# A change to a kernel

A Trainium2 kernel in raw Bass. Each change is traced through the code before it is run; then its result is given, and at the end why.

## The reference

~~~python
import numpy as np
import jax
import jax.numpy as jnp
def _softmax(x, axis=-1):
    return jax.nn.softmax(x, axis=axis)
def _gelu(x):
    return jax.nn.gelu(x, approximate=True)
def _silu(x):
    return jax.nn.silu(x)
def _sigmoid(x):
    return jax.nn.sigmoid(x)
def _layernorm(x, axis=-1, eps=1e-05):
    m = jnp.mean(x, axis=axis, keepdims=True)
    v = jnp.var(x, axis=axis, keepdims=True)
    return (x - m) / jnp.sqrt(v + eps)
def _scatter_add(tgt, idx, src, axis=0):
    return tgt.at[idx].add(src)
def _segment_sum(src, seg, n):
    return jax.ops.segment_sum(src, seg, n)
kernel_name = 'mk_adj_resnorm_d1_adj_r2_c579a3'
def setup_inputs(seed: int=0):
    np.random.seed(seed)
    _w = jnp.asarray
    def _rec_inputs():
        import jax
        import jax.numpy as jnp
        _gk = jax.random.key(seed)
        x = -0.0002928 + 1 * jax.random.normal(jax.random.fold_in(_gk, 1), (4096, 256), jnp.float32)
        _a = jax.random.bernoulli(jax.random.fold_in(_gk, 2), 0.00195312, (4096, 4096))
        _a = jnp.logical_or(_a, jnp.swapaxes(_a, -1, -2))
        _a = jnp.logical_or(_a, jnp.eye(4096, dtype=bool))
        _af = _a.astype(jnp.float32)
        _af = _af * jax.random.uniform(jax.random.fold_in(_gk, 3), (4096, 4096), jnp.float32, 0.05, 5.41998)
        adj = _af
        return (x, adj)
    x, adj = _rec_inputs()
    def _L0_gnn_setup():
        import jax, jax.numpy as jnp
        import numpy as np
        N = 4096
        D = 256
        EPS = 1e-12
        key = jax.random.key(seed)
        k1, k2 = jax.random.split(key)
        cur = jax.random.normal(k1, (N, D), dtype=jnp.float32)
        incidence_m = jax.random.normal(k2, (N, N), dtype=jnp.float32)
        return {'cur': cur, 'incidence_m': incidence_m}
    _L0_gnn_all = _L0_gnn_setup()
    _L0_gnn_in = {k: v for k, v in _L0_gnn_all.items() if k in ()}
    del _L0_gnn_all
    return {'x': x, 'adj': adj}
def reference(x, adj):
    import jax
    import jax.numpy as jnp
    def _L0_gnn_ref(cur, incidence_m):
        import jax, jax.numpy as jnp
        import numpy as np
        N = 4096
        D = 256
        EPS = 1e-12
        mask = incidence_m > 0
        head = jax.lax.stop_gradient(mask.astype(incidence_m.dtype))
        head = head / jnp.maximum(jnp.sqrt(jnp.sum(head * head, axis=-1, keepdims=True)), EPS)
        inc = incidence_m + head
        edge_fea = inc @ cur
        edge_degree = jnp.sum(inc, axis=-1, keepdims=True)
        return edge_fea / edge_degree
    x = _layernorm(x + _L0_gnn_ref(x, adj), axis=-1)
    return x
_drawn_inputs = setup_inputs
def setup_inputs(seed=0):
    import zlib
    import numpy as np
    out = dict(_drawn_inputs(seed))
    spreads = {}
    factors = {}
    for name, (base, spread) in spreads.items():
        noise = np.random.default_rng([zlib.crc32(name.encode()), seed]).standard_normal(out[name].shape)
        drawn = base * np.exp(spread * noise) if base else spread * noise
        out[name] = jnp.asarray(drawn.astype(out[name].dtype))
    for name, factor in factors.items():
        out[name] = (out[name] * factor).astype(out[name].dtype)
    return out
~~~

## The kernel

This version passes the check below. Lines that stand in the diff are not repeated here, as marked.

~~~python
import concourse.bass as bass
from concourse import mybir
from contextlib import ExitStack
def gnn_resnorm_kernel(nc: bass.Bass, x: bass.AP, adj: bass.AP, out: bass.AP):
    fp32 = mybir.dt.float32
    fp32r = mybir.dt.float32r
    bf16 = mybir.dt.bfloat16
    ALU = mybir.AluOpType
    ACT = mybir.ActivationFunctionType
    P = 128
    N, D = x.shape
    TILES = N // P
    SQ = 32
    G = P // SQ
    COLS = N // G
    B = COLS // SQ
    NATIVE = 6
    SPLIT = B - NATIVE
    EPS = 1e-5
    SIGN_SCALE = 2.0 ** 60
    SIGN_BIAS = -2.0 ** -90
    FOUR_DMAS = 16 * G
    PORT_ORDER = [0, 2, 1, 3]
    adj_v = adj.rearrange("(t q r) (g c) -> t g r q c", q=G, r=SQ, g=G)
    x_v = x.rearrange("(g b j) d -> g j b d", g=G, j=SQ)
    x_rows = x.rearrange("(t p) d -> t p d", p=P)
    out_rows = out.rearrange("(t p) d -> t p d", p=P)
    ctx = ExitStack()
    with ctx:
        def sb(name, shape, dt):
            return ctx.enter_context(nc.sbuf_tensor(name, shape, dt))
        def pb(name, shape, dt):
            return ctx.enter_context(nc.psum_tensor(name, shape, dt))
        def sem(name):
            return ctx.enter_context(nc.semaphore(name))
        raw = sb("raw", [P, 2, G, COLS], fp32)
        inc = sb("inc", [P, G, COLS], fp32)
        incT = sb("incT", [P, 2, B, G, SQ], fp32)
        x_split = sb("x_split", [P, SPLIT, 2, D], fp32r)
        x_native = sb("x_native", [P, NATIVE, D], fp32)
        inc_split0 = sb("inc_split0", [P, 2, SPLIT, G, SQ], fp32r)
        with nc.sbuf_tensor("x_stage", [P, SPLIT, D], fp32) as x_stage:
            pass
        inc_split1 = sb("inc_split1", [P, 2, SPLIT, G, SQ], fp32r)
        inc_split = [inc_split0, inc_split1]
        rows = sb("rows", [P, 7, D], fp32)
        xres = rows[:, 0:2, :]
        y_main = rows[:, 2, :]
        y = rows[:, 3:5, :]
        result = rows[:, 5:7, :]
        sign_out = sb("sign_out", [P, COLS], bf16)
        part_sums = sb("part_sums", [P, 2, 2, G], fp32)
        count = sb("count", [P, 2, G], fp32)
        norm = sb("norm", [P, 2, G], fp32)
        half = sb("half", [P, G], fp32)
        minus_half = sb("minus_half", [P, 1], fp32)
        sign_bias = sb("sign_bias", [P, 1], fp32)
        table_load = sb("table_load", [P, 1], fp32)
        quad_sum = sb("quad_sum", [P, P], fp32)
        own_quarter = sb("own_quarter", [P, G], fp32)
        deg_pick = sb("deg_pick", [P, G], fp32)
        deg = sb("deg", [P, 1], fp32)
        rdeg = sb("rdeg", [P, 1], fp32)
        stats = sb("stats", [P, 6], fp32)
        stats_seen = sb("stats_seen", [P, 1], fp32)
        mean_var = sb("mean_var", [P, 2, 2], fp32)
        var_eps = sb("var_eps", [P, 2], fp32)
        rstd = sb("rstd", [P, 2], fp32)
# ... lines 69 to 88 stand in the diff
        scaled_ready = sem("scaled_ready")
        inc_ready = sem("inc_ready")
        incT_ready = sem("incT_ready")
        hi_by_act = sem("hi_by_act")
        hi_by_pool = sem("hi_by_pool")
        lo_by_pool = sem("lo_by_pool")
        native_done = sem("native_done")
        hi_used = sem("hi_used")
        edge_ready = sem("edge_ready")
        dve_step = sem("dve_step")
        y_ready = sem("y_ready")
        var_ready = sem("var_ready")
        rstd_ready = sem("rstd_ready")
        result_ready = sem("result_ready")
        stored = [sem(f"stored{s}") for s in range(2)]
        block = ctx.enter_context(nc.Block())
# ... lines 105 to 112 stand in the diff
            return x_split[:, X_AT[c]:X_AT[c + 1], h, :]
        def x_staged(c):
            return x_stage[:, X_AT[c]:X_AT[c + 1], :]
        def hi_of(s, q):
            return inc_split[s][:, 0, :, q, :]
        def lo_of(s, q):
            return inc_split[s][:, 1, :, q, :]
        def steps_to(t):
            return 5 * t - FIRST_SPLIT if t >= FIRST_SPLIT else 4 * t
        def load_piece(eng, t, s, k, g):
            eng.dma_start(raw[SQ * g:SQ * (g + 1), s, k, :], adj_v[t, g, :, k, :]).then_inc(raw_in[s][k], 16)
        @block.sync
        def _(sp):
            def load_quarter(t, s, k, reuse):
                if reuse:
                    sp.wait_ge(inc_ready, G * t - 2 * G + k + 1)
                for g in PORT_ORDER:
                    load_piece(sp, t, s, k, g)
            def load_residual(t, s, reuse):
                if reuse:
                    sp.wait_ge(y_ready, t - 1)
                sp.dma_start(xres[:, s, :], x_rows[t]).then_inc(xres_in[s], 16)
            def store(t, s):
                sp.wait_ge(result_ready, t + 1)
                sp.dma_start(out_rows[t], result[:, s, :]).then_inc(stored[s], 16)
            for k in range(G):
                for g in (0, 1):
                    load_piece(sp, 0, 0, k, g)
            for g in PORT_ORDER:
                sp.dma_start(x_native[SQ * g:SQ * (g + 1), :, :], x_v[g, :, SPLIT:B, :]).then_inc(x_native_in, 16)
            for k in range(G):
                load_quarter(1, 1, k, False)
            for c in range(4):
                for g in PORT_ORDER:
                    sp.dma_start(x_stage[SQ * g:SQ * (g + 1), X_AT[c]:X_AT[c + 1], :],
                                 x_v[g, :, X_AT[c]:X_AT[c + 1], :]).then_inc(x_in[c], 16)
            for s in range(2):
                load_residual(s, s, False)
            for s in range(2):
                for k in range(G):
                    load_quarter(2 + s, s, k, True)
            with sp.Fori(2, PAIRS) as u:
                for s in range(2):
                    t = 2 * u + s
                    for k in range(G):
                        load_quarter(t, s, k, True)
                    store(t - 4, s)
                    load_residual(t - 2, s, True)
            for s in range(2):
                store(TILES - 4 + s, s)
                load_residual(TILES - 2 + s, s, True)
            for s in range(2):
                store(TILES - 2 + s, s)
            for s in range(2):
# ... lines 167 to 186 stand in the diff
                if reuse and not staged:
# ... lines 188 to 206 stand in the diff
                if signs1:
                    scale_quarter(t + 1, 1 - s, 0)
                if signs2:
# ... lines 210 to 244 stand in the diff
            tile(TILES - 1, 1, PAIRS - 1, signs1=False, signs2=False)
        @block.gpsimd
        def _(pool):
            nc.gpsimd.memset(quad_sum[:, :], 0.0).then_inc(const_step, 1)
            nc.gpsimd.memset(half[:, :], 0.5)
            nc.gpsimd.memset(minus_half[:, :], -0.5)
            nc.gpsimd.memset(sign_bias[:, :], SIGN_BIAS)
            nc.gpsimd.memset(own_quarter[:, :], 0.0).then_inc(const_step, 1)
            pool.wait_ge(const_step, 2)
            for g in range(G):
                v = quad_sum[:, :].rearrange("p (g j) -> p g j", g=G)
                nc.gpsimd.affine_select(out=v, in_=v, compare_op=ALU.not_equal, fill=0.5, base=-SQ * g,
                                        pattern=[[0, G], [-1, SQ]], channel_multiplier=1).then_inc(const_step, 1)
                pool.wait_ge(const_step, 3 + g)
            for g in range(G):
# ... lines 260 to 266 stand in the diff
                nc.gpsimd.tensor_tensor(rstd[:, s:s + 1], var_eps[:, s:s + 1], minus_half[:, :],
                                        ALU.pow).then_inc(rstd_ready, 1)
            def low_quarter(t, s, q, reuse=False, behind=None):
                if reuse:
                    pool.wait_ge(edge_ready, t - 1)
                if behind is not None:
                    pool.wait_ge(incT_ready, G * t + behind + 1)
                t_split = t - FIRST_SPLIT
                if q in ACT_HI:
                    pool.wait_ge(hi_by_act, len(ACT_HI) * t_split + ACT_HI.index(q) + 1)
                else:
                    pool.wait_ge(hi_by_pool, len(POOL_HI) * t_split + POOL_HI.index(q) + 1)
                nc.gpsimd.tensor_tensor(lo_of(s, q), incT[:, s, 0:SPLIT, q, :], hi_of(s, q).bitcast(fp32),
                                        ALU.subtract).then_inc(lo_by_pool, 1)
# ... lines 281 to 313 stand in the diff
            tile(TILES - 2, 0)
            tile(TILES - 1, 1, more=False)
            for s in range(2):
                rstd_of(TILES - 2 + s, s)
        @block.vector
        def _(dve):
            def split_x_lo(c):
# ... lines 321 to 339 stand in the diff
                                               accum_out=part_sums[:, s, 0, q:q + 1]).then_inc(inc_ready, 1)
            def transpose_quarter(t, s, q, slot_split=True, reuse_slot=True):
                if q == 0:
                    if slot_split:
                        dve.wait_ge(lo_by_pool, G * (t - FIRST_SPLIT) - G)
                    elif reuse_slot:
                        dve.wait_ge(edge_ready, t - 1)
                    if slot_split:
                        dve.wait_ge(native_done, t - 1 - FIRST_SPLIT)
                dve.wait_ge(inc_ready, G * t + q + 1)
                nc.vector.transpose(incT[:, s, :, q, :],
                                    inc[:, q, :].rearrange("p (b j) -> p b j", j=SQ)).then_inc(incT_ready, 1)
            def residual(t, s, u, native=False):
                def step(ins):
# ... lines 354 to 360 stand in the diff
                after(1)
                step(nc.vector.reciprocal(rdeg[:, :], deg[:, :]))
                yield
                dve.wait_ge(edge_ready, t + 1)
                dve.wait_ge(xres_in[s], 16 * (u + 1))
                after(2)
                if native:
                    nc.vector.scalar_tensor_tensor(y[:, s, :], edge[s][:, 0:D], rdeg[:, :], xres[:, s, :],
                                                   ALU.mult, ALU.add).then_inc(y_ready, 1)
                else:
                    step(nc.vector.scalar_tensor_tensor(y_main[:, :], edge[s][:, D:2 * D], rdeg[:, :], xres[:, s, :],
                                                        ALU.mult, ALU.add))
                    yield
                    after(3)
                    nc.vector.scalar_tensor_tensor(y[:, s, :], edge[s][:, 0:D], rdeg[:, :], y_main[:, :],
                                                   ALU.mult, ALU.add).then_inc(y_ready, 1)
                yield
                dve.wait_ge(y_ready, t + 1)
                step(nc.vector.bn_stats(stats[:, :], y[:, s, :]))
                yield
                after(4)
                nc.vector.tensor_copy(stats_seen[:, :], stats[:, 0:1])
                step(nc.vector.bn_aggr(mean_var[:, s, :], stats[:, :]))
                yield
                after(5)
                nc.vector.tensor_scalar(var_eps[:, s:s + 1], mean_var[:, s, 1:2], EPS, None,
                                        ALU.add).then_inc(var_ready, 1)
                yield
            def normalise(t, s, u, reuse):
                dve.wait_ge(rstd_ready, t + 1)
                if reuse:
                    dve.wait_ge(stored[s], 16 * u)
                nc.vector.tensor_scalar(result[:, s, :], y[:, s, :], mean_var[:, s, 0:1], rstd[:, s:s + 1],
                                        ALU.subtract, ALU.mult).then_inc(result_ready, 1)
            def tile(t, s, u, native=False, slot_split=True, norm_before=True, reuse_result=True, more=True):
                steps = residual(t - 2, s, u - 1, native)
                inc_quarter(t, s, 0)
                next(steps, None)
                if norm_before:
                    normalise(t - 3, 1 - s, u - 2 + s, reuse_result)
                inc_quarter(t, s, 1)
                next(steps, None)
                transpose_quarter(t, s, 0, slot_split)
                next(steps, None)
                inc_quarter(t, s, 2)
                next(steps, None)
                if more:
                    count_of(t + 1, 1 - s)
                transpose_quarter(t, s, 1, slot_split)
                next(steps, None)
                inc_quarter(t, s, 3)
                next(steps, None)
# ... lines 413 to 439 stand in the diff
                tile(2 * u, 0, u)
                tile(2 * u + 1, 1, u)
            tile(TILES - 2, 0, PAIRS - 1)
            tile(TILES - 1, 1, PAIRS - 1, more=False)
            normalise(TILES - 3, 1, PAIRS - 2, True)
            for s in range(2):
                for _ in residual(TILES - 2 + s, s, PAIRS - 1):
                    pass
# ... lines 448 to 471 stand in the diff
            def native_matmul(s, b, x_of_b, start, stop):
                return nc.tensor.matmul(edge[s][:, 0:D], incT[:, s, b, :, :].rearrange("p q j -> p (q j)"), x_of_b,
                                        start=start, stop=stop)
            def native_tile(t, s, middle):
                pe.wait_ge(incT_ready, G * t + G)
                if t == 0:
                    pe.wait_ge(x_native_in, FOUR_DMAS)
                for n in range(NATIVE):
                    if n in middle:
                        middle[n]()
                    native_matmul(s, SPLIT + n, x_native[:, n, :], n == 0, False)
                for b in range(SPLIT):
                    if t == 0 and b in X_AT:
                        pe.wait_ge(x_in[X_AT.index(b)], FOUR_DMAS)
                    if NATIVE + b in middle:
# ... lines 487 to 508 stand in the diff
                                                start=False, stop=False)
# ... lines 510 to 535 stand in the diff
    import concourse.bacc as _bacc
    from concourse import mybir as _mybir
    from concourse.bass_utils import run_bass_kernel_spmd as _run
    nc = _bacc.Bacc("TRN2", target_bir_lowering=False, num_devices=1)
    arrays, args = {}, []
    for name in _INS:
        a = _np.ascontiguousarray(inputs[name])
        arrays[f"in_{name}_dram"] = a
        args.append(nc.dram_tensor(f"in_{name}_dram", a.shape, _mybir.dt.from_np(a.dtype), kind="ExternalInput").ap())
    shape = inputs["x"].shape
    args.append(nc.dram_tensor("out_0_dram", shape, _mybir.dt.float32, kind="ExternalOutput").ap())
    gnn_resnorm_kernel(nc, *args)
    r = _run(nc, [arrays], core_ids=[0])
    return r.results[0]["out_0_dram"]
~~~

## The check

Each version is built for the chip and then run in the instruction-level simulator with its race detector on. The run must end, and the outputs must be finite and agree with the reference within bounds. A version can fail by a data race, a semaphore race, a deadlock, NaN or inf, wrong values, a read of memory that it has not written, or a refusal by the build. The simulator fills memory that was never written with NaN and refuses most reads of bytes that still belong to an earlier tile.

## Change 1, to the kernel above

~~~diff
--- before.py
+++ after.py
@@ -69,20 +69,21 @@
         scaled = [pb(f"scaled{i}", [P, COLS], fp32) for i in range(2)]
         edge = [pb(f"edge{i}", [P, 512], fp32) for i in range(2)]
         sums = [pb(f"sums{i}", [P, 512], fp32) for i in range(2)]
-        first_sums = [sums[0], sums[1], edge[0], edge[1]]
+        early_sums = [[sums[0], sums[1], edge[0], edge[1]], [sums[0], sums[1], edge[1], sums[0]],
+                      [sums[1]] * 4, [sums[0]] * 4]
+        early_read = [[0, 0, 0, 0], [1, 2, 4, 5], [8, 9, 10, 11], [8, 13, 14, 15]]
         raw_in = [[sem(f"raw_in{s}{k}") for k in range(G)] for s in range(2)]
         x_in = [sem(f"x_in{i}") for i in range(4)]
         x_native_in = sem("x_native_in")
         x_hi_by_act = sem("x_hi_by_act")
-        x_lo_by_pool = sem("x_lo_by_pool")
         x_lo_by_dve = sem("x_lo_by_dve")
         xres_in = [sem(f"xres_in{s}") for s in range(2)]
         consts_ready = sem("consts_ready")
         const_step = sem("const_step")
         signs_ready = sem("signs_ready")
-        first_summed = sem("first_summed")
-        first_count = sem("first_count")
-        first_norm = sem("first_norm")
+        early_summed = sem("early_summed")
+        early_count = sem("early_count")
+        early_norm = sem("early_norm")
         summed = sem("summed")
         count_ready = sem("count_ready")
         norm_ready = sem("norm_ready")
@@ -105,8 +106,8 @@
         PAIRS = TILES // 2
         FIRST_SPLIT = 2
         X_AT = [0, 7, 14, 20, SPLIT]
-        X_LO_POOL = [0, 1]
-        X_LO_DVE = [2, 3]
+        X_PIECES = len(X_AT) - 1
+        EARLY = 4
         ACT_HI = [0, 3]
         POOL_HI = [1, 2]
         def x_part(c, h):
@@ -167,20 +168,22 @@
                 sp.wait_ge(stored[s], 16 * PAIRS)
         @block.scalar
         def _(act):
-            def sign_quarter(t, s, u, q, first=False, reuse=True):
+            def sign_quarter(t, s, u, q, first=False, reuse=True, early_reuse=False):
                 act.wait_ge(raw_in[s][q], (u + 1) * FOUR_DMAS)
                 if not first:
                     act.wait_ge(signs_ready, G * t + q)
-                if q == 0 and reuse:
-                    act.wait_ge(summed, t - 2)
+                if early_reuse:
+                    act.wait_ge(early_summed, G * (t - 2) + q + 1)
+                elif q == 0 and reuse:
+                    act.wait_ge(summed, t - 3)
                 nc.scalar.activation(sign_out[:, :], raw[:, s, q, :], ACT.Sign, scale=SIGN_SCALE,
                                      bias=sign_bias[:, 0:1], accum_out=part_sums[:, s, 1, q:q + 1]).then_inc(signs_ready, 1)
-            def scale_quarter(t, s, q, first=False):
-                if first:
-                    act.wait_ge(first_norm, q + 1)
+            def scale_quarter(t, s, q, early=False):
+                if early:
+                    act.wait_ge(early_norm, G * t + q + 1)
                 elif q == 0:
-                    act.wait_ge(norm_ready, t)
-                if not first or q >= 2:
+                    act.wait_ge(norm_ready, t - EARLY + 1)
+                if G * t + q - 1 > 0 if early else True:
                     act.wait_ge(inc_ready, G * t + q - 1)
                 nc.scalar.mul(scaled[q % 2][:, :], raw[:, s, q, :], norm[:, s, q:q + 1]).then_inc(scaled_ready, 1)
             def round_quarter(t, s, q, reuse=True, staged=False):
@@ -188,19 +191,18 @@
                     act.wait_ge(hi_used, t - 1 - FIRST_SPLIT)
                 if staged:
                     act.wait_ge(edge_ready, t - 1)
-                    act.wait_ge(x_lo_by_pool, len(X_LO_POOL))
-                    act.wait_ge(x_lo_by_dve, len(X_LO_DVE))
+                    act.wait_ge(x_lo_by_dve, X_PIECES)
                 act.wait_ge(incT_ready, G * t + q + 1)
                 nc.scalar.copy(hi_of(s, q), incT[:, s, 0:SPLIT, q, :]).then_inc(hi_by_act, 1)
             def split_x_hi(c):
                 act.wait_ge(x_in[c], FOUR_DMAS)
                 nc.scalar.copy(x_part(c, 0), x_staged(c)).then_inc(x_hi_by_act, 1)
-            def tile(t, s, u, signs1=True, signs2=True, reuse=True, staged=False):
+            def tile(t, s, u, signs1=True, signs2=True, early_reuse=False):
                 scale_quarter(t, s, 2)
                 if signs1:
-                    sign_quarter(t + 1, 1 - s, u + s, 2)
-                    sign_quarter(t + 1, 1 - s, u + s, 3)
-                round_quarter(t, s, 0, reuse, staged)
+                    sign_quarter(t + 1, 1 - s, u + s, 2, early_reuse=early_reuse)
+                    sign_quarter(t + 1, 1 - s, u + s, 3, early_reuse=early_reuse)
+                round_quarter(t, s, 0)
                 scale_quarter(t, s, 3)
                 if signs2:
                     sign_quarter(t + 2, s, u + 1, 0)
@@ -210,35 +212,63 @@
                     sign_quarter(t + 2, s, u + 1, 1)
                 if signs1:
                     scale_quarter(t + 1, 1 - s, 1)
-                round_quarter(t, s, 3, reuse, staged)
+                round_quarter(t, s, 3)
             for k in range(G):
                 for g in (2, 3):
                     load_piece(act, 0, 0, k, g)
             act.wait_ge(consts_ready, 1)
             nc.scalar.activation(table_load[:, :], sign_bias[:, :], ACT.Sign)
-            sign_quarter(0, 0, 0, 0, first=True, reuse=False)
-            sign_quarter(0, 0, 0, 1, reuse=False)
-            scale_quarter(0, 0, 0, first=True)
-            sign_quarter(0, 0, 0, 2, reuse=False)
-            scale_quarter(0, 0, 1, first=True)
-            sign_quarter(0, 0, 0, 3, reuse=False)
-            scale_quarter(0, 0, 2, first=True)
-            scale_quarter(0, 0, 3, first=True)
+            def sign_early(t, q):
+                sign_quarter(t, t % 2, t // 2, q, first=(t == 0 and q == 0), early_reuse=(t >= 2), reuse=False)
+            def scale_early(t, q):
+                scale_quarter(t, t % 2, q, early=True)
+            sign_early(0, 0)
+            sign_early(0, 1)
+            scale_early(0, 0)
+            sign_early(0, 2)
+            scale_early(0, 1)
+            sign_early(0, 3)
+            scale_early(0, 2)
+            scale_early(0, 3)
+            sign_early(1, 0)
+            sign_early(1, 1)
+            scale_early(1, 0)
+            sign_early(1, 2)
+            scale_early(1, 1)
+            sign_early(1, 3)
+            scale_early(1, 2)
+            scale_early(1, 3)
+            for c in range(X_PIECES):
+                split_x_hi(c)
+            sign_early(2, 0)
+            sign_early(2, 1)
+            scale_early(2, 0)
+            sign_early(2, 2)
+            scale_early(2, 1)
+            round_quarter(2, 0, 0, reuse=False)
+            sign_early(2, 3)
+            scale_early(2, 2)
+            sign_early(3, 0)
+            scale_early(2, 3)
+            sign_early(3, 1)
+            scale_early(3, 0)
+            sign_early(3, 2)
+            round_quarter(2, 0, 3, reuse=False)
+            scale_early(3, 1)
+            sign_early(3, 3)
+            scale_early(3, 2)
+            round_quarter(3, 1, 0, staged=True)
+            scale_early(3, 3)
             for q in range(G):
-                sign_quarter(1, 1, 0, q, reuse=False)
-            for q in range(G):
-                scale_quarter(1, 1, q)
-            for c in range(4):
-                split_x_hi(c)
-            for q in range(G):
-                sign_quarter(2, 0, 1, q, reuse=False)
-            scale_quarter(2, 0, 0)
-            scale_quarter(2, 0, 1)
-            sign_quarter(3, 1, 1, 0)
-            sign_quarter(3, 1, 1, 1)
-            tile(2, 0, 1, reuse=False)
-            tile(3, 1, 1, staged=True)
-            with act.Fori(2, PAIRS - 1) as u:
+                sign_quarter(4, 0, 2, q, early_reuse=True)
+            round_quarter(3, 1, 3, staged=True)
+            sign_quarter(5, 1, 2, 0, early_reuse=True)
+            scale_quarter(4, 0, 0)
+            sign_quarter(5, 1, 2, 1, early_reuse=True)
+            scale_quarter(4, 0, 1)
+            tile(4, 0, 2, early_reuse=True)
+            tile(5, 1, 2)
+            with act.Fori(3, PAIRS - 1) as u:
                 tile(2 * u, 0, u)
                 tile(2 * u + 1, 1, u)
             tile(TILES - 2, 0, PAIRS - 1, signs2=False)
@@ -260,7 +290,7 @@
                 last = nc.gpsimd.memset(own_quarter[SQ * g:SQ * (g + 1), g:g + 1], 2.0)
             last.then_inc(consts_ready, 1)
             def norm_of(t, s):
-                pool.wait_ge(count_ready, t)
+                pool.wait_ge(count_ready, t - EARLY + 1)
                 nc.gpsimd.tensor_tensor(norm[:, s, :], count[:, s, :], half[:, :], ALU.pow).then_inc(norm_ready, 1)
             def rstd_of(t, s):
                 pool.wait_ge(var_ready, t + 1)
@@ -281,33 +311,43 @@
             def round_quarter(t, s, q):
                 nc.gpsimd.tensor_scalar(hi_of(s, q), incT[:, s, 0:SPLIT, q, :], 1.0, 1.0,
                                         ALU.mult, ALU.mult).then_inc(hi_by_pool, 1)
-            def split_x_lo(c):
-                pool.wait_ge(x_hi_by_act, c + 1)
-                nc.gpsimd.tensor_tensor(x_part(c, 1), x_staged(c), x_part(c, 0).bitcast(fp32),
-                                        ALU.subtract).then_inc(x_lo_by_pool, 1)
-            def tile(t, s, reuse=True, staged=False, more=True):
+            def norm_early(t, q):
+                pool.wait_ge(early_count, G * t + q + 1)
+                nc.gpsimd.tensor_tensor(norm[:, t % 2, q:q + 1], count[:, t % 2, q:q + 1], half[:, 0:1],
+                                        ALU.pow).then_inc(early_norm, 1)
+            def tile(t, s, more=True):
                 if more:
                     norm_of(t + 1, 1 - s)
-                if staged:
-                    pool.wait_ge(x_hi_by_act, len(X_AT) - 1)
-                    pool.wait_ge(x_lo_by_dve, len(X_LO_DVE))
-                low_quarter(t, s, 0, reuse, behind=1)
+                low_quarter(t, s, 0, True, behind=1)
                 round_quarter(t, s, 1)
                 rstd_of(t - 2, s)
                 low_quarter(t, s, 1, behind=2)
                 round_quarter(t, s, 2)
                 low_quarter(t, s, 2)
                 low_quarter(t, s, 3)
-            for q in range(G):
-                pool.wait_ge(first_count, q + 1)
-                nc.gpsimd.tensor_tensor(norm[:, 0, q:q + 1], count[:, 0, q:q + 1], half[:, 0:1],
-                                        ALU.pow).then_inc(first_norm, 1)
-            norm_of(1, 1)
-            for c in X_LO_POOL:
-                split_x_lo(c)
-            norm_of(2, 0)
-            tile(2, 0, reuse=False)
-            tile(3, 1, staged=True)
+            for t in range(3):
+                for q in range(G):
+                    norm_early(t, q)
+            low_quarter(2, 0, 0, behind=1)
+            round_quarter(2, 0, 1)
+            low_quarter(2, 0, 1, behind=2)
+            round_quarter(2, 0, 2)
+            rstd_of(0, 0)
+            norm_early(3, 0)
+            norm_early(3, 1)
+            low_quarter(2, 0, 2)
+            norm_early(3, 2)
+            low_quarter(2, 0, 3)
+            norm_early(3, 3)
+            pool.wait_ge(x_lo_by_dve, X_PIECES)
+            low_quarter(3, 1, 0, True, behind=1)
+            round_quarter(3, 1, 1)
+            norm_of(4, 0)
+            rstd_of(1, 1)
+            low_quarter(3, 1, 1, behind=2)
+            round_quarter(3, 1, 2)
+            low_quarter(3, 1, 2)
+            low_quarter(3, 1, 3)
             with pool.Fori(2, PAIRS - 1) as u:
                 tile(2 * u, 0)
                 tile(2 * u + 1, 1)
@@ -321,19 +361,19 @@
                 dve.wait_ge(x_hi_by_act, c + 1)
                 nc.vector.tensor_tensor(x_part(c, 1), x_staged(c), x_part(c, 0).bitcast(fp32),
                                         ALU.subtract).then_inc(x_lo_by_dve, 1)
-            def first_count_of(q):
-                dve.wait_ge(first_summed, q + 1)
-                nc.vector.tensor_scalar(count[:, 0, q:q + 1], first_sums[q][:, 0:1], float(N // 2), 1.0,
-                                        ALU.add, ALU.max).then_inc(first_count, 1)
+            def count_early(t, q):
+                dve.wait_ge(early_summed, G * t + q + 1)
+                nc.vector.tensor_scalar(count[:, t % 2, q:q + 1], early_sums[t][q][:, 2 * G + q:2 * G + q + 1],
+                                        float(N // 2), 1.0, ALU.add, ALU.max).then_inc(early_count, 1)
             def count_of(t, s):
-                dve.wait_ge(summed, t)
+                dve.wait_ge(summed, t - 1)
                 nc.vector.tensor_scalar(count[:, s, :], sums[s][:, G:2 * G], float(N // 2), 1.0,
                                         ALU.add, ALU.max).then_inc(count_ready, 1)
             def inc_quarter(t, s, q, reuse=True, reuse_deg=True):
                 if reuse:
                     dve.wait_ge(incT_ready, G * t - G + q + 1)
                 if reuse_deg and q == 0:
-                    dve.wait_ge(summed, t)
+                    dve.wait_ge(summed, t - 1)
                 dve.wait_ge(scaled_ready, G * t + q + 1)
                 nc.vector.scalar_tensor_tensor(inc[:, q, :], raw[:, s, q, :], 0.0, scaled[q % 2][:, :],
                                                ALU.is_gt, ALU.add,
@@ -354,7 +394,7 @@
                     ins.then_inc(dve_step, 1)
                 def after(k):
                     dve.wait_ge(dve_step, steps_to(t) + k - (1 if native and k > 2 else 0))
-                dve.wait_ge(summed, t + 2)
+                dve.wait_ge(summed, t + 1)
                 step(nc.vector.scalar_tensor_tensor(deg_pick[:, :], sums[s][:, 0:G], 1.0, own_quarter[:, :],
                                                     ALU.mult, ALU.mult, accum_out=deg[:, :]))
                 yield
@@ -413,27 +453,52 @@
                 transpose_quarter(t, s, 2, slot_split)
                 next(steps, None)
                 transpose_quarter(t, s, 3, slot_split)
-            first_count_of(0)
-            first_count_of(1)
+            def tile_early(t, s, native_before):
+                steps = residual(t - 2, s, t // 2 - 1, True) if native_before else iter(())
+                if t == 2:
+                    count_early(t, 0)
+                count_early(t, 1)
+                for q in range(G):
+                    inc_quarter(t, s, q, True, native_before)
+                    if t == 3 and q == 0:
+                        normalise(0, 0, 0, False)
+                    next(steps, None)
+                    if q < 2:
+                        count_early(t, q + 2)
+                    if t == 2 and q == 3:
+                        count_early(3, 0)
+                    transpose_quarter(t, s, q, False, native_before)
+                    if q > 0:
+                        next(steps, None)
+            count_early(0, 0)
+            count_early(0, 1)
             inc_quarter(0, 0, 0, False, False)
-            first_count_of(2)
+            count_early(0, 2)
             transpose_quarter(0, 0, 0, False, False)
             inc_quarter(0, 0, 1, False, False)
-            first_count_of(3)
+            count_early(0, 3)
             transpose_quarter(0, 0, 1, False, False)
             inc_quarter(0, 0, 2, False, False)
             transpose_quarter(0, 0, 2, False, False)
+            count_early(1, 0)
             inc_quarter(0, 0, 3, False, False)
             transpose_quarter(0, 0, 3, False, False)
-            count_of(1, 1)
-            for q in range(G):
-                inc_quarter(1, 1, q, True, False)
-                transpose_quarter(1, 1, q, False, False)
-            for c in X_LO_DVE:
+            count_early(1, 1)
+            inc_quarter(1, 1, 0, True, False)
+            transpose_quarter(1, 1, 0, False, False)
+            count_early(1, 2)
+            inc_quarter(1, 1, 1, True, False)
+            transpose_quarter(1, 1, 1, False, False)
+            count_early(1, 3)
+            inc_quarter(1, 1, 2, True, False)
+            transpose_quarter(1, 1, 2, False, False)
+            inc_quarter(1, 1, 3, True, False)
+            transpose_quarter(1, 1, 3, False, False)
+            for c in range(X_PIECES):
                 split_x_lo(c)
-            count_of(2, 0)
-            tile(2, 0, 1, native=True, slot_split=False, norm_before=False)
-            tile(3, 1, 1, native=True, slot_split=False, reuse_result=False)
+            tile_early(2, 0, True)
+            tile_early(3, 1, True)
+            count_of(4, 0)
             tile(4, 0, 2, reuse_result=False)
             tile(5, 1, 2)
             with dve.Fori(3, PAIRS - 1) as u:
@@ -448,24 +513,28 @@
                 normalise(TILES - 2 + s, s, PAIRS - 1, True)
         @block.tensor
         def _(pe):
-            def sum_first(q):
-                pe.wait_ge(signs_ready, q + 1)
-                nc.tensor.matmul(first_sums[q][:, 0:1], quad_sum[:, :], part_sums[:, 0, 1, q:q + 1],
-                                 start=True, stop=True).then_inc(first_summed, 1)
-            def sum_signs(t, s):
-                pe.wait_ge(signs_ready, G * t + G)
-                nc.tensor.matmul(sums[s][:, G:2 * G], quad_sum[:, :], part_sums[:, s, 1, :],
+            def sum_early(t, q):
+                pe.wait_ge(signs_ready, G * t + q + 1)
+                if early_read[t][q]:
+                    pe.wait_ge(early_count, early_read[t][q])
+                if t == 3 and q == 0:
+                    pe.wait_ge(dve_step, steps_to(0) + 1)
+                nc.tensor.matmul(early_sums[t][q][:, 2 * G + q:2 * G + q + 1], quad_sum[:, :],
+                                 part_sums[:, t % 2, 1, q:q + 1], start=True, stop=True).then_inc(early_summed, 1)
+            def sum_degree(t, s):
+                pe.wait_ge(incT_ready, G * t + G)
+                pe.wait_ge(early_count, G * (t + 1) + G)
+                nc.tensor.matmul(sums[s][:, 0:G], quad_sum[:, :], part_sums[:, s, 0, :],
                                  start=True, stop=True).then_inc(summed, 1)
-            def sum_quadrants(t, s, reuse=True, signs=True, first=False):
+            def sum_quadrants(t, s, signs=True, early=False):
                 pe.wait_ge(incT_ready, G * t + G)
                 if signs:
                     pe.wait_ge(signs_ready, G * t + 3 * G)
-                if first:
-                    pe.wait_ge(first_count, G)
+                if early:
+                    pe.wait_ge(early_count, EARLY * G)
                 else:
-                    pe.wait_ge(count_ready, t)
-                if reuse:
-                    pe.wait_ge(dve_step, steps_to(t - 2) + 1)
+                    pe.wait_ge(count_ready, t - EARLY + 1)
+                pe.wait_ge(dve_step, steps_to(t - 2) + 1)
                 nc.tensor.matmul(sums[s][:, 0:2 * G], quad_sum[:, :],
                                  part_sums[:, s, :, :].rearrange("p k q -> p (k q)"),
                                  start=True, stop=True).then_inc(summed, 1)
@@ -487,22 +556,23 @@
                         middle[NATIVE + b]()
                     last = native_matmul(s, b, x_stage[:, b, :], False, b == SPLIT - 1)
                 return last
-            def native_products(t, s, signs):
+            def native_products(t, s, middle):
                 pe.wait_ge(incT_ready, G * t + G)
                 pe.wait_ge(y_ready, t - 1)
                 for n in range(NATIVE):
+                    if ("native", n) in middle:
+                        middle["native", n]()
                     last = native_matmul(s, SPLIT + n, x_native[:, n, :], n == 0, False)
-                    if n == SUMS_AT:
-                        sum_quadrants(t, s, signs=signs)
                 last.then_inc(native_done, 1)
-            def split_products(t, s, first):
+            def split_products(t, s, first, middle):
                 t_split = t - FIRST_SPLIT
                 pe.wait_ge(hi_by_act, len(ACT_HI) * (t_split + 1))
                 pe.wait_ge(hi_by_pool, len(POOL_HI) * (t_split + 1))
                 if first:
-                    pe.wait_ge(x_lo_by_pool, len(X_LO_POOL))
-                    pe.wait_ge(x_lo_by_dve, len(X_LO_DVE))
+                    pe.wait_ge(x_lo_by_dve, X_PIECES)
                 for b in range(SPLIT):
+                    if ("hi", b) in middle:
+                        middle["hi", b]()
                     for c0, c1 in ((0, D), (D, 2 * D)) if b == 0 else ((0, 2 * D),):
                         last = nc.tensor.matmul(edge[s][:, c0:c1], inc_split[s][:, 0, b, :, :].rearrange("p q j -> p (q j)"),
                                                 x_split[:, b, :, :].rearrange("p h d -> p (h d)")[:, c0:c1],
@@ -510,26 +580,35 @@
                 last.then_inc(hi_used, 1)
                 pe.wait_ge(lo_by_pool, G * t_split + G)
                 for b in range(SPLIT):
+                    if ("lo", b) in middle:
+                        middle["lo", b]()
                     last = nc.tensor.matmul(edge[s][:, D:2 * D], inc_split[s][:, 1, b, :, :].rearrange("p q j -> p (q j)"),
                                             x_split[:, b, 0, :], start=False, stop=(b == SPLIT - 1))
                 last.then_inc(edge_ready, 1)
-            SUMS_AT = 3
-            def tile(t, s, signs=True, first=False):
-                native_products(t, s, signs)
-                split_products(t, s, first)
+            def tile(t, s, middle, first=False):
+                native_products(t, s, middle)
+                split_products(t, s, first, middle)
+            SUMS_AT = ("native", 4)
             pe.wait_ge(consts_ready, 1)
             for q in range(G):
-                sum_first(q)
-            native_tile(0, 0, {3: lambda: sum_signs(1, 1)}).then_inc(edge_ready, 1)
-            native_tile(1, 1, {12: lambda: sum_quadrants(0, 0, reuse=False, first=True),
-                               26: lambda: sum_quadrants(1, 1, reuse=False)}).then_inc(edge_ready, 1)
-            tile(2, 0, first=True)
-            tile(3, 1)
+                sum_early(0, q)
+            sum_early(1, 0)
+            sum_early(1, 1)
+            native_tile(0, 0, {1: lambda: sum_early(1, 2), 6: lambda: sum_early(1, 3)}).then_inc(edge_ready, 1)
+            native_tile(1, 1, {2: lambda: sum_degree(0, 0), 6: lambda: sum_early(2, 0), 11: lambda: sum_early(2, 1),
+                               16: lambda: sum_early(2, 2), 20: lambda: sum_early(2, 3),
+                               23: lambda: sum_degree(1, 1), 26: lambda: sum_early(3, 0),
+                               30: lambda: sum_early(3, 1)}).then_inc(edge_ready, 1)
+            tile(2, 0, {("hi", 2): lambda: sum_early(3, 2), ("hi", 10): lambda: sum_early(3, 3),
+                        ("lo", 10): lambda: sum_quadrants(2, 0, early=True)}, first=True)
+            tile(3, 1, {("lo", 4): lambda: sum_quadrants(3, 1, early=True)})
             with pe.Fori(2, PAIRS - 1) as u:
                 for s in range(2):
-                    tile(2 * u + s, s)
-            tile(TILES - 2, 0, signs=False)
-            tile(TILES - 1, 1, signs=False)
+                    t = 2 * u + s
+                    tile(t, s, {SUMS_AT: lambda: sum_quadrants(t, s)})
+            for s in range(2):
+                t = TILES - 2 + s
+                tile(t, s, {SUMS_AT: lambda: sum_quadrants(t, s, signs=False)})
 _INS = ["x", "adj"]
 def kernel(**inputs):
     import numpy as _np
~~~

### Trace

1. Hunks in order.
   - Setup: `early_sums`/`early_read` replace `first_sums`. Columns 8..11 of `sums`/`edge` hold quarter sums. `early_summed/count/norm` replace `first_*`, and `x_lo_by_pool` goes.
   - Constants: `X_PIECES`=4, `EARLY`=4.
   - ACT: sign and scale waits are renumbered, with a hand-ordered prologue for tiles 0..5 and the loop from u=3.
   - Pool: `norm_early`, renumbered `norm_of`, no x split, hand-ordered tiles 2 and 3.
   - DVE: `count_early`, `summed` waits lowered by one, `tile_early`, all four x pieces split here.
   - PE: `sum_early`, `sum_degree`, renumbered `sum_quadrants`, `middle` dictionaries.

2. Sizes: G=4, COLS=1024, B=32, SPLIT=26, TILES=32. PSUM holds `scaled` 2×4 KiB (4 banks), `edge` 2 and `sums` 2, which is 8 banks and unchanged. Column 2G+q ≤ 11 is inside 512. The largest middle key, 30, is within 6+26.

3. Renumbering of `summed`. `sum_degree(0)`→1, `sum_degree(1)`→2, `sum_quadrants(t)`→t+1 from t=2. Signs of t are summed by `sum_quadrants(t-2)`, so `count_of(t)` needs t-1, as written. A sign of t overwrites what `sum_quadrants(t-4)` read, and the wait is t-3. `inc_quarter` overwrites degrees read at value t-1, and waits t-1. `residual` waits t+1. `count_ready` becomes t-3 at `count_of(t)`, matching `t - EARLY + 1` in `norm_of`, `scale_quarter` and `sum_quadrants`. All agree.

4. Can a PE write meet a DVE read in one bank? The Trainium skill states that a collision is by bank and quadrant, so disjoint columns do not help. `early_count` is 4t+q+1.
   - (1,0) to sums0 waits 1, the reader (0,0). (1,1) to sums1 waits 2. (1,2) to edge1 waits 4, the reader (0,3). (1,3) to sums0 waits 5, the reader (1,0).
   - `sum_degree(0,0)` to sums0 waits 8, the reader (1,3).
   - (2,0..3) to sums1 wait 8..11. `sum_degree(1,1)` waits 12.
   - (3,0) to sums0 waits only 8, while `deg_pick` of tile 0 also reads sums0. `if t == 3 and q == 0: pe.wait_ge(dve_step, steps_to(0) + 1)` is 1, the `deg_pick` step itself. This closes it.
   - (3,1..3) wait 13..15. `sum_quadrants(2,0)` waits 16 and step 1. `sum_quadrants(3,1)` waits 16 and step 5, tile 1's `deg_pick`.

5. The `edge` banks: does `native_tile(0,0)` overwrite edge0 before count (0,2) reads it? It waits `incT_ready` 4. Count (0,2) is ahead of transpose (0,0) in DVE's strict FIFO. Edge1: count (1,2) precedes transpose (1,3), and `native_tile(1,1)` waits 8. Both are closed by `pe.wait_ge(incT_ready, G * t + G)`.

6. Does `start=True` in a shared bank damage other columns? The Trainium skill says it clears bits, not data. Degrees in columns 0..3 and sums in 8..11 are each single matmuls, so nothing accumulates across them.

7. Deadlock, tiles 0 and 1. ACT sign (1,0) follows scale (0,3), which needs `inc_ready` 2. PE `sum_early(1,0)` needs signs 5. DVE count (1,0) then goes ahead of inc (0,3), whose scale is already issued. PE enters `native_tile(0,0)` at incT 4. (1,2) needs signs 7: sign (1,2) follows scale (1,0), needing norm 5 and inc 3, both available. (1,3) follows scale (1,1), needing inc 4 and norm 6. The x_in waits depend on loads with no wait. Nothing loops.

8. Tile 2. DVE counts (2,0) and (2,1) need PE middles 6 and 11. Signs (2,0) and (2,1) follow the x splits, which need no tile 2 result. Inc (2,0) needs scaled 9 and summed 1; both come earlier. Count (2,2) needs PE key 16: sign (2,2) follows scale (2,0). Count (2,3) needs key 20: sign (2,3) follows `round_quarter(2,0,0)`, needing incT 9, which is transpose (2,0), issued before count (2,3). Key 23 needs count 12. Count (3,0) needs key 26 and sign (3,0), which precedes scale (2,3) on ACT. Key 30 needs count 13 and sign (3,1). No cycle.

9. Pool against DVE at tile 3. Pool does `rstd_of(0,0)` before `norm_early(3,0)`; var 0 is issued by DVE at q=3 of tile 2, before count (3,0). There are seven `next` calls for six native yields, with four `dve_step` increments, so `after` matches `steps_to(1)`=4. `normalise(0, 0, 0, False)` needs rstd 1, already on Pool before norm (3,0). Count (3,2) needs PE ("hi",2), hence hi_by_act 2 from `round_quarter(2,0,3)`, after sign (3,2), and hi_by_pool 2, before rstd. Count (3,3) needs ("hi",10), sign (3,3), after scale (3,1), norm 14: count (3,1) is at DVE's tile 3 start. Scale (3,3) needs norm 16, which Pool issues after low (2,3). Closed.

10. Handover. `sum_quadrants(2,0)` at ("lo",10) needs lo 4 and signs 20. ACT signs (4,q) follow scale (3,3) and need raw slots freed by inc 9..12. Summed 3 then releases `count_of(4,0)`, `norm_of(4,0)`, and `rstd_of(1,1)` behind it. PE tile 3 needs hi_by_pool 4, after `rstd_of(1,1)`, whose var 2 precedes `count_of(4,0)`. `sum_quadrants(3,1)` needs signs 24: sign (5,3) follows scale (4,2), needing inc 17. DVE inc (4,0) needs scaled 17 and summed 3. `count_of(5,1)` comes after inc (4,2), needing scaled 19, already issued. Sync loads t=5 after storing tile 0 (result 1) and y 1, and loads t=6 after result 2, normalised early in tile 4. No cycle.

11. Reuse of small buffers. Part_sums for signs of t≥2 wait `early_summed` 4(t-2)+q+1, through tile 5, including (5,2) and (5,3) inside `tile(4, 0, 2, early_reuse=True)`. Sign (6,0) waits summed 3. `norm_early(2,q)` overwrites `norm[:,0,q]`: sign (2,q) follows scale (0,3) in ACT order, then sum, count and norm chain by semaphores. `norm_of(4,0)` overwrites columns read by scale (2,q): signs 20 follow scale (3,3). `count[:,0]` follows the same chain.

12. x_stage overlaps inc_split1. Writers: ACT `staged=True` waits edge_ready 2 and x_lo 4; Pool waits x_lo 4 and then, in `low_quarter(3, 1, 0, True, behind=1)`, edge_ready 2. Readers are PE (edge_ready 2), DVE (x_lo) and ACT's own split, which x_lo follows. Closed. `split_products` first waits x_lo 4, which covers x_hi.

13. Loops, middle and last. Lambdas in PE's loop are called at once, so `t, s` are current. At t=10 `sum_quadrants` waits signs 52, count 7 and summed becomes 11, consistent with step 3. At t=31 count is 28, `count_of(31)` from DVE tile 30, and signs are not needed. `G * t + q - 1 > 0 if early else True` parses as a conditional on `early`, so a loop register is never compared there. Signs are issued sequentially: ACT's prologue ends at (5,1) and `tile(4)` starts at (5,2).

14. New operands: VectorE reads one PSUM column with immediates; Pool's pow is SBUF only; PE reads SBUF. All are legal. No removed semaphore name remains in the printed lines.

15. Forecast: a pass. The riskiest new access is `sum_early(3,0)` into sums0 beside the `deg_pick` read, closed by the `dve_step` wait. The next risk is the long hand-made issue order, which steps 7 to 10 found free of cycles.

Verdict before the run: it passes the check (chance of passing: 88 in 100).

### Result

The version passed the check. It also gave the right result on a Trainium2 chip.

## Why change 1 passed

A near version deadlocked:

~~~text
DeadlockException: Deadlock detected!
simulate(): machine quiescent with 33 timeline(s) still parked — deadlock:
  core 0 I-1068: parked on SemWait { wait: SyncWait { sync_type: semaphore, id: 138, ant_name: Some("rstd_ready"), wait_mode: sem_ge_imm, wait_value: Some(1), wait_reg: None }, receive_overhead_ns: 7 }
  core 0 I-1642: parked on SemWait { wait: SyncWait { sync_type: semaphore, id: 121, ant_name: Some("early_count"), wait_mode: sem_ge_imm, wait_value: Some(14), wait_reg: None }, receive_overhead_ns: 29 }
[cut]
~~~

From that version to this one:

~~~diff
--- before.py
+++ after.py
@@ -331,10 +331,10 @@
             low_quarter(2, 0, 0, behind=1)
             round_quarter(2, 0, 1)
-            norm_early(3, 0)
             low_quarter(2, 0, 1, behind=2)
             round_quarter(2, 0, 2)
+            rstd_of(0, 0)
+            norm_early(3, 0)
             norm_early(3, 1)
             low_quarter(2, 0, 2)
-            rstd_of(0, 0)
             norm_early(3, 2)
             low_quarter(2, 0, 3)
@@ -456,10 +456,16 @@
             def tile_early(t, s, native_before):
                 steps = residual(t - 2, s, t // 2 - 1, True) if native_before else iter(())
+                if t == 2:
+                    count_early(t, 0)
+                count_early(t, 1)
                 for q in range(G):
-                    count_early(t, q)
-                    inc_quarter(t, s, q, t > 0, native_before)
+                    inc_quarter(t, s, q, True, native_before)
                     if t == 3 and q == 0:
                         normalise(0, 0, 0, False)
                     next(steps, None)
+                    if q < 2:
+                        count_early(t, q + 2)
+                    if t == 2 and q == 3:
+                        count_early(3, 0)
                     transpose_quarter(t, s, q, False, native_before)
                     if q > 0:
~~~

The change could most easily have broken in the issue order between Pool and DVE at tile 3. DVE runs `normalise(0, 0, 0, False)` inside `tile_early(3, 1, True)`, and it waits for `rstd_ready` 1, which Pool's `rstd_of(0, 0)` raises. Each engine takes its waits in program order, so whatever Pool waits for before that line must not lie behind `normalise` on DVE. This rule follows from the code's program order.

In the near version Pool ran `norm_early(3, 1)` first, which waits for `early_count` 4·3+1+1 = 14. DVE's fourteenth count, `count_early(3, 1)`, came at q=1 of tile 3, after `normalise`. DVE waited for Pool and Pool for DVE.

The message shows parked waits for both semaphores: `rstd_ready` at 1 and `early_count` at 14. The first is DVE's `normalise(0, 0, 0, False)`, the only line that waits for `rstd_ready` 1. The second fits Pool's `norm_early(3, 1)` and also PE's `sum_early(3, 2)`, since `early_read[3][2]` is 14, and the message names no engine. If instructions are numbered in the order of the code, I-1642 comes after DVE's I-1068 and would be PE's, with Pool's own wait among the cut lines. PE's wait would also be unmet because DVE stands at `normalise`.

The passing version issues `rstd_of(0, 0)` before `norm_early(3, 0)`, and DVE issues `count_early(3, 0)` and `count_early(3, 1)` before `normalise`. Either move appears to cut this cycle; each alone was not run. `rstd_of(0, 0)` itself needs `var_ready` 1, the sixth `next` of tile 2, which precedes `count_early(3, 0)`.

The trace in hindsight. The forecast was right. Step 9 decided it: it placed `rstd_of(0,0)` ahead of `norm_early(3,0)` and `normalise(0, 0, 0, False)` behind a wait that Pool had already been able to meet. That is the order the near version lacked. Step 15 ranked the sums0 bank first and this issue order second, while the near run broke at the second. The pass settles the order questions of steps 7 to 10 for the simulator, and those of steps 4 and 5. For `sum_early(3,0)` beside `deg_pick` the argument rests on the `dve_step` wait; the chip run gave the right result. Step 14's claim on removed names covers printed lines only.

To carry over. When a hand-ordered prologue interleaves two engines, list for each wait what the other engine must first pass to raise it. Here a Pool wait placed ahead of `rstd_of` needed a DVE count that stood behind `normalise`.
